# Sparse graph-attention tile loop: residual add, layer norm and softmax steps redistributed over PE, ACT and DVE, with the last mask scans retimed

A Trainium2 kernel in raw Bass, reviewed for correctness before it was run.

## The reference

~~~python
import numpy as np
import jax
import jax.numpy as jnp
def _softmax(x, axis=-1):
    return jax.nn.softmax(x, axis=axis)
def _gelu(x):
    return jax.nn.gelu(x, approximate=True)
def _silu(x):
    return jax.nn.silu(x)
def _sigmoid(x):
    return jax.nn.sigmoid(x)
def _layernorm(x, axis=-1, eps=1e-05):
    m = jnp.mean(x, axis=axis, keepdims=True)
    v = jnp.var(x, axis=axis, keepdims=True)
    return (x - m) / jnp.sqrt(v + eps)
def _scatter_add(tgt, idx, src, axis=0):
    return tgt.at[idx].add(src)
def _segment_sum(src, seg, n):
    return jax.ops.segment_sum(src, seg, n)
kernel_name = 'mk_adj_resnorm_d1_adj_r2_83be5f'
def setup_inputs(seed: int=0):
    np.random.seed(seed)
    _w = jnp.asarray
    def _rec_inputs():
        import jax
        import jax.numpy as jnp
        _gk = jax.random.key(seed)
        x = -0.0005207 + 1.001 * jax.random.normal(jax.random.fold_in(_gk, 1), (4096, 256), jnp.float32)
        _a = jax.random.bernoulli(jax.random.fold_in(_gk, 2), 0.000488281, (4096, 4096))
        _af = _a.astype(jnp.float32)
        adj = _af
        return (x, adj)
    x, adj = _rec_inputs()
    def _L0_gnn_setup():
        import jax, jax.numpy as jnp
        import numpy as np
        N = 2048
        INPUT_DIM = 256
        KEY_DIM = 64
        OUT_DIM = 256
        N_HEADS = 8
        def _xavier_normal(key, shape, gain):
            fan_in, fan_out = (shape[-2], shape[-1])
            std = gain * (2.0 / (fan_in + fan_out)) ** 0.5
            return jax.random.normal(key, shape, dtype=jnp.float32) * std
        key = jax.random.key(seed)
        kx, ka, kk, kq, kv, ko = jax.random.split(key, 6)
        gain = 2.0 ** 0.5
        node_matrix = jax.random.normal(kx, (N, INPUT_DIM), dtype=jnp.float32)
        adjacency_matrix = jax.random.randint(ka, (N, N), 0, 2).astype(jnp.float32)
        Wks = _xavier_normal(kk, (N_HEADS, INPUT_DIM, KEY_DIM), gain)
        Wqs = _xavier_normal(kq, (N_HEADS, INPUT_DIM, KEY_DIM), gain)
        Wvs = _xavier_normal(kv, (N_HEADS, INPUT_DIM, KEY_DIM), gain)
        Wo = _xavier_normal(ko, (N_HEADS, KEY_DIM, OUT_DIM), gain)
        return {'node_matrix': node_matrix, 'adjacency_matrix': adjacency_matrix, 'Wks': Wks, 'Wqs': Wqs, 'Wvs': Wvs, 'Wo': Wo}
    _L0_gnn_all = _L0_gnn_setup()
    _L0_gnn_in = {k: v for k, v in _L0_gnn_all.items() if k in ('Wks', 'Wqs', 'Wvs', 'Wo')}
    del _L0_gnn_all
    return {'x': x, 'adj': adj, 'L0_gnn_Wks': _L0_gnn_in['Wks'], 'L0_gnn_Wqs': _L0_gnn_in['Wqs'], 'L0_gnn_Wvs': _L0_gnn_in['Wvs'], 'L0_gnn_Wo': _L0_gnn_in['Wo']}
def reference(x, adj, L0_gnn_Wks, L0_gnn_Wqs, L0_gnn_Wvs, L0_gnn_Wo):
    import jax
    import jax.numpy as jnp
    def _L0_gnn_ref(node_matrix, adjacency_matrix, Wks, Wqs, Wvs, Wo):
        import jax, jax.numpy as jnp
        import numpy as np
        N = 2048
        INPUT_DIM = 256
        KEY_DIM = 64
        OUT_DIM = 256
        N_HEADS = 8
        def _xavier_normal(key, shape, gain):
            fan_in, fan_out = (shape[-2], shape[-1])
            std = gain * (2.0 / (fan_in + fan_out)) ** 0.5
            return jax.random.normal(key, shape, dtype=jnp.float32) * std
        n = adjacency_matrix.shape[0]
        adj = jnp.maximum(adjacency_matrix, jnp.eye(n, dtype=adjacency_matrix.dtype))
        keys = jnp.einsum('nj,hjk->hnk', node_matrix, Wks)
        queries = jnp.einsum('nj,hjk->hnk', node_matrix, Wqs)
        values = jnp.einsum('nj,hjk->hnk', node_matrix, Wvs)
        key_dim = Wks.shape[-1]
        atts = jnp.einsum('hqk,hmk->hqm', queries, keys) / key_dim ** 0.5
        atts = atts - 1e+16 * (1.0 - adj)[None, :, :]
        atts = jax.nn.softmax(atts, axis=-1)
        return jnp.einsum('hqm,hmk,hko->qo', atts, values, Wo)
    x = _layernorm(x + _L0_gnn_ref(x, adj, L0_gnn_Wks, L0_gnn_Wqs, L0_gnn_Wvs, L0_gnn_Wo), axis=-1)
    return x
_drawn_inputs = setup_inputs
def setup_inputs(seed=0):
    import zlib
    import numpy as np
    out = dict(_drawn_inputs(seed))
    spreads = {}
    factors = {}
    for name, (base, spread) in spreads.items():
        noise = np.random.default_rng([zlib.crc32(name.encode()), seed]).standard_normal(out[name].shape)
        drawn = base * np.exp(spread * noise) if base else spread * noise
        out[name] = jnp.asarray(drawn.astype(out[name].dtype))
    for name, factor in factors.items():
        out[name] = (out[name] * factor).astype(out[name].dtype)
    return out
~~~

## The kernel before

This version passed the check below.

Parts that the change does not touch are left out, as marked.

~~~python
import numpy as np
import concourse.bass as bass
from concourse import mybir
from contextlib import ExitStack
def graph_attention_resnorm_kernel(nc, x, adj, wks, wqs, wvs, wo, out):
    fp32 = mybir.dt.float32
    bf16 = mybir.dt.bfloat16
    i32 = mybir.dt.int32
    u32 = mybir.dt.uint32
    ALU = mybir.AluOpType
    ACT = mybir.ActivationFunctionType
    AX = mybir.AxisListType
    P = 128
    N, D = x.shape
    H, _, KD = wks.shape
    HK = H * KD
    T = N // P
    DC = D // P
    HC = HK // P
    EPS = 1e-5
    BIG = 1e16
    SCALE = float(KD) ** -0.5
    BANK = 512
    NB = N // BANK
    DIGITS = N // BANK
    KEY = BANK
    SEGS = 4
    SEG = BANK // SEGS
    LEVELS = 3
    BIAS = 127 * KEY
    NEAR = 16
    CAND = LEVELS * SEGS * 8
    GT = 16
    G = T // GT
    CAPS = [12, 5, 5, 4, 4, 4, 3, 3, 3, 3, 2, 2, 2, 2, 2, 1]
    LIMITS = [(0, 1, 12), (1, 3, 5), (3, 6, 4), (6, 10, 3), (10, 15, 2), (15, 16, 1)]
    ORDER = [15, 14, 13, 12, 11, 10, 9, 8, 7, 6, 0, 5, 4, 3, 2, 1] + [GT + i for i in (1, 2, 3, 4, 5, 6, 0, 7, 8, 9, 10, 11, 12, 13, 14, 15)]
    CAP = [CAPS[i % GT] for i in ORDER]
    SLOTS = 25
    def rooms():
        user = [-1] * SLOTS
        plan = []
        for t, c in enumerate(CAP):
            a = min(range(SLOTS - c + 1), key=lambda a: (max(user[a:a + c]), a))
            plan.append((a, max(user[a:a + c]) + 1))
            user[a:a + c] = [t] * c
        return plan
    ROOM = rooms()
    PIECE = 6
    TURNS, TILES, SCANS, BATCH = 4, 8, 6, 3
    EARLY = TURNS * SCANS
    BATCHES = [(a, min(BATCH, T - a)) for a in range(0, T, BATCH)]
    STEPS = 4 + 4 * LEVELS + 1 + 3 * BATCH + 3
    NBAD = 2 * len(BATCHES) + G * len(LIMITS)
    RING = 8
    SIDES = 4
    RESULTS = 6
    X_AHEAD = 2
    LAG = 7
    SORT_AT = 8
    ORDER_AT = 12
    LISTS_AT = 13
    HALF = N // 2
    kv = nc.dram_tensor("kv_table", (N, 2 * HK), fp32, kind="Internal").ap()
    order = nc.dram_tensor("order_table", (N, 1 + NEAR), i32, kind="Internal").ap()
    ctx = ExitStack()
    with ctx:
        def sb(name, shape, dt=fp32):
            return ctx.enter_context(nc.sbuf_tensor(name, shape, dt))
        def sem(name):
            return ctx.enter_context(nc.semaphore(name))
        ident = sb("ident", [P, P])
        digit = sb("digit", [P, DIGITS, P], bf16)
        column = sb("column", [2, BANK], bf16)
        column_lo = sb("column_lo", [1, BANK], bf16)
        ones2 = sb("ones2", [2, P], bf16)
        ones = sb("ones", [P, P], bf16)
        before = sb("before", [P, P], bf16)
        ones_f = sb("ones_f", [P, NEAR * GT])
        degrees = sb("degrees", [P, NEAR, GT])
        nodes = sb("nodes", [P, T], i32)
# ... lines 82 to 111 left out
        spent = row[:].rearrange("p b c -> p (b c)")
        prod = spent[:, 0:PIECE * HK].rearrange("p (a c) -> p a c", c=HK)
        xq = spent[:, PIECE * HK:PIECE * HK + RING * D].rearrange("p (u d) -> p u d", d=D)
        lg = sb("lg", [P, SIDES, CAPS[0], H])
        pr = sb("pr", [P, SIDES, CAPS[0], H])
        mx = sb("mx", [P, SIDES, H])
        sm = sb("sm", [P, SIDES, H])
        inv = sb("inv", [P, SIDES, H])
        o_sb = sb("o_sb", [P, HK])
        oT_sb = sb("oT_sb", [P, HC, P])
        joined_sb = sb("joined_sb", [P, RESULTS, D])
        st = sb("st", [P, SIDES, 6])
        mv4 = sb("mv4", [P, SIDES, 2])
        lnv = sb("lnv", [P, SIDES, 1])
        rs4 = sb("rs4", [P, SIDES, 1])
        logits = adj_sb[:, 0, :, :].rearrange("p h m -> p (h m)")
        kT = adj_sb[0:KD, 1, :, :].rearrange("p h m -> p (h m)")
        spare = arena[:].rearrange("p a c -> p (a c)")
        taken = [0]
        def carve(shape):
            n = int(np.prod(shape[1:]))
            v = spare[0:shape[0], taken[0]:taken[0] + n]
            taken[0] += n
            return v.rearrange("p (a c) -> p a c", c=shape[2]) if len(shape) == 3 else v
        vh = carve([P, T, KD])
        res = carve([P, T, D])
        woh = carve([KD, D])
        k_nat = carve([P, 4, KD])
        wqh = carve([P, DC, KD])
        x_nat = carve([P, D])
        x_natT = carve([P, DC, P])
        qT = carve([KD, P])
        pT = carve([P, 2, BANK])
        o_n = carve([P, KD])
        oT = carve([KD, P])
        nmax = sb("nmax", [P, 1])
# ... lines 148 to 153 left out
        banks = [ctx.enter_context(nc.psum_tensor(f"bank{i}", [P, BANK], fp32)) for i in range(8)]
        PACK, XT, KV = 0, 2, 4
        XQ_PS, OT_PS, Q_PS, O_PS, Y_PS = 2, 3, 4, 6, 7
# ... lines 157 to 187 left out
        xqT_ps = sem("xqT_ps")
        shifted = sem("shifted")
        xqT_ok = sem("xqT_ok")
        q_ps = sem("q_ps")
        weighted = sem("weighted")
        o_copied = sem("o_copied")
        oT_ps = sem("oT_ps")
        oT_copied = sem("oT_copied")
        y_ps = sem("y_ps")
        bad_ok = sem("bad_ok")
        bad_ps = sem("bad_ps")
        eps_ok = sem("eps_ok")
        exps = sem("exps")
        moments = sem("moments")
        ln_ok = sem("ln_ok")
        rs_ok = sem("rs_ok")
        base_ok = sem("base_ok")
        decoded = sem("decoded")
        named = sem("named")
        placed = sem("placed")
        mask_ok = sem("mask_ok")
        excess_ok = sem("excess_ok")
        scores = sem("scores")
        products = sem("products")
        masked = sem("masked")
        maxima = sem("maxima")
        sums = sem("sums")
        inverses = sem("inverses")
        probs = sem("probs")
        half_moments = sem("half_moments")
        bad_part = sem("bad_part")
        x_in = [sem(f"x_in{i}") for i in range(4)]
        adj_in = [sem(f"adj_in{i}") for i in range(2)]
        rows_out = [sem(f"rows_out{i}") for i in range(4)]
        kv_in = [sem(f"kv_in{i}") for i in range(RING)]
        xq_in = [sem(f"xq_in{i}") for i in range(RING)]
        given = [sem(f"given{i}") for i in range(RESULTS)]
# ... lines 225 to 280 left out
        def _(sp):
# ... lines 282 to 289 left out
            sp.dma_start(column[1:2, :], column_lo[0:1, :]).then_inc(column_in, 16)
            def load_adj(t, b, first=False):
                if not first:
                    sp.wait_ge(adj_used, t - 1)
                sp.dma_start(adj_sb[:, b, :, :].rearrange("p h m -> p (h m)"), adj_t[t, :, :]).then_inc(adj_in[b], 16)
            def store(n, b):
                sp.wait_ge(kv_copied, n * 2 + 2)
                sp.sem_inc(passed_sp, 1)
                sp.dma_start(kv_v[n, :, :], row[:, b, 0:2 * HK]).then_inc(rows_out[b], 16)
            def turn(i, first=False, last=False):
                for e in range(TILES):
                    n = i * TILES + e
# ... lines 302 to 312 left out
            def read_order(g):
                sp.wait_ge(order_out, (g + 1) * (16 * GT))
                sp.dma_start(srt[:, g * GT:(g + 1) * GT, :], order_g[g, :, :, :]).then_inc(order_in, 16)
            every_turn(sp, turn, lambda: None)
            for n in (T - 2, T - 1):
# ... lines 318 to 349 left out
        def _(pool):
            nc.gpsimd.memset(ident[:], 0.0).then_inc(ident_zero, 1)
            nc.gpsimd.iota(column[0:1, :], [[256, BANK // 256], [0, 256]], base=0, channel_multiplier=0,
                           allow_small_or_imprecise_dtypes=True).then_inc(column_ok, 1)
            nc.gpsimd.iota(column_lo[:], [[0, BANK // 256], [1, 256]], base=0, channel_multiplier=0,
                           allow_small_or_imprecise_dtypes=True).then_inc(column_ok, 1)
            pool.wait_ge(ident_zero, 1)
            nc.gpsimd.affine_select(out=ident[:], in_=ident[:], compare_op=ALU.not_equal, fill=1.0, base=0,
                                    pattern=[[-1, P]], channel_multiplier=1).then_inc(ident_ok, 1)
            nc.gpsimd.memset(before[:], 0.0).then_inc(before_zero, 1)
            nc.gpsimd.memset(ones[:], 1.0).then_inc(sort_consts, 1)
            nc.gpsimd.iota(degrees[:], [[-1, NEAR], [0, GT]], base=NEAR, channel_multiplier=0,
                           allow_small_or_imprecise_dtypes=True).then_inc(sort_consts, 1)
            nc.gpsimd.iota(nodes[:], [[P, T]], base=0, channel_multiplier=1).then_inc(sort_consts, 1)
            pool.wait_ge(before_zero, 1)
            nc.gpsimd.affine_select(out=before[:], in_=before[:], compare_op=ALU.is_gt, fill=-1.0, base=0,
                                    pattern=[[1, P]], channel_multiplier=-1).then_inc(sort_consts, 1)
            nc.gpsimd.memset(arena[:], 0.0).then_inc(arena_zero, 1)
            pool.wait_ge(arena_zero, 1)
            def write_order(g):
                pool.wait_ge(rank_ok, g + 1)
                for i in range(g * GT, (g + 1) * GT):
                    nc.gpsimd.indirect_dma_start(order[:, :], bass.IndirectOffsetOnAxis(ap=rank[:, i:i + 1], axis=0),
                                                 rec[:, i, :], None).then_inc(order_out, 16)
            write_order(0)
            for b in range(4):
                pool.wait_ge(rows_out[b], 16 * (T // 4))
            def fetch_x(t):
                place = ORDER[t]
                pool.wait_ge(near_ok, t // GT + 1)
                if t >= RING:
                    pool.wait_ge(joined, t - RING + 1)
                nc.gpsimd.indirect_dma_start(xq[:, t % RING, :], None, x[:, :],
                                             bass.IndirectOffsetOnAxis(ap=near[:, place, 0:1], axis=0)).then_inc(xq_in[t % RING], 16)
            def fetch(t):
                place = ORDER[t]
                if ROOM[t][1]:
                    pool.wait_ge(pv_ps, ROOM[t][1])
                for a in range(CAP[t]):
                    nc.gpsimd.indirect_dma_start(gathered(t)[:, a, :], None, kv[:, :],
                                                 bass.IndirectOffsetOnAxis(ap=near[:, place, 1 + a:2 + a], axis=0),
                                                 bounds_check=N - 1, oob_is_err=False).then_inc(kv_in[t % RING], 16)
            def give(t):
                pool.wait_ge(normed, t + 1)
                nc.gpsimd.indirect_dma_start(out[:, :], bass.IndirectOffsetOnAxis(ap=near[:, ORDER[t], 0:1], axis=0),
                                             joined_sb[:, t % RESULTS, :], None).then_inc(given[t % RESULTS], 16)
            for t in range(X_AHEAD):
                fetch_x(t)
# ... lines 398 to 406 left out
            for b in range(RESULTS):
                pool.wait_ge(given[b], 16 * len(range(b, T, RESULTS)))
            pool.sem_inc(sparse_done, 1)
        @block.tensor
        def _(pe):
            pe.wait_ge(ident_ok, 1)
            pe.wait_ge(digits_ok, 2 + DIGITS)
            pe.wait_ge(w_in, 16 * 2 * DC)
            def pack(t, b, first=False):
                pe.wait_ge(diag_ok, t + 1)
                if not first:
# ... lines 418 to 423 left out
                last.then_inc(adj_used, 1)
                nc.tensor.matmul(packed_ps, ones2[:], column[:], start=False, stop=True).then_inc(packed, 1)
            def project(n, b, x_loads, first=False):
                pe.wait_ge(x_in[b], x_loads * 16)
                for c in range(DC):
# ... lines 429 to 439 left out
            def places(g):
# ... lines 441 to 443 left out
                nc.tensor.matmul(banks[PACK][:, NEAR * GT:2 * NEAR * GT], before[:], flat, start=True,
                                 stop=True).then_inc(place_ps, 1)
            def turn(i, first=False, last=False):
                for e in range(TILES):
                    project(i * TILES + e, e % 4, i * (TILES // 4) + e // 4 + 1, first=(first and e < 2))
# ... lines 449 to 460 left out
            def turned(t):
                pe.wait_ge(xq_in[t % RING], (t // RING + 1) * 16)
                for c in range(DC):
                    last = nc.tensor.transpose(banks[XQ_PS][:, c * P:(c + 1) * P], xq[:, t % RING, c * P:(c + 1) * P], ident[:])
                last.then_inc(xqT_ps, 1)
            def query(t):
                if t >= 2:
                    pe.wait_ge(shifted, t - 1)
                pe.wait_ge(xqT_ok, t + 1)
                for c in range(DC):
                    last = nc.tensor.matmul(banks[Q_PS + t % 2][:], xT[:, 0, c, :], w[:, c, 2 * HK:],
                                            start=(c == 0), stop=(c == DC - 1))
                last.then_inc(q_ps, 1)
            def accumulate(t):
                pe.wait_ge(weighted, t + 1)
                v = gathered(t)
                for a in range(CAP[t]):
                    last = nc.tensor.matmul(banks[O_PS][:], ident[:], v[:, a, HK:], start=(a == 0), stop=(a == CAP[t] - 1))
                last.then_inc(pv_ps, 1)
            def turn_sum(t):
                pe.wait_ge(o_copied, t + 1)
                for k in range(HC):
                    last = nc.tensor.transpose(banks[OT_PS][:, k * P:(k + 1) * P], o_sb[:, k * P:(k + 1) * P], ident[:])
                last.then_inc(oT_ps, 1)
            def project_sum(t):
                if t:
                    pe.wait_ge(joined, t)
                pe.wait_ge(oT_copied, t + 1)
                for k in range(HC):
                    last = nc.tensor.matmul(banks[Y_PS][:, 0:D], oT_sb[:, k, :], wo_sb[:, k, :],
                                            start=(k == 0), stop=(k == HC - 1))
                last.then_inc(y_ps, 1)
            pe.wait_ge(wq_in, 16 * DC)
            pe.wait_ge(wo_in, 16)
            pe.wait_ge(kv_copied, 2 * T)
            for t in range(2):
                turned(t)
                query(t)
            turned(2)
            for v in range(T + 1):
                if v:
                    accumulate(v - 1)
                if v + 2 < T:
                    query(v + 2)
                if EARLY + v < T:
                    pack(EARLY + v, (EARLY + v) % 2)
                if v == SORT_AT:
                    places(1)
                if v:
# ... lines 510 to 514 left out
            pe.wait_ge(bad_ok, 1)
            nc.tensor.matmul(banks[PACK][:, 0:NBAD], ones_f[:, 0:P], bad[:], start=True, stop=True).then_inc(bad_ps, 1)
            pe.wait_ge(flag_ok, 1)
            crowded = pe.value_load(flag[0:1, 0:1], min_val=0, max_val=1 << 20)
            pe.wait_ge(sparse_done, 1)
            with pe.If(crowded > 0):
                for count in (g_head_done, g_kT_ps, g_qT_ps, g_pT_ps, g_pv, g_s_ps):
                    pe.sem_inc(count, 1)
                with pe.Fori(0, H) as h:
# ... lines 524 to 533 left out
                    with pe.Fori(0, T) as t:
# ... lines 535 to 547 left out
                        for c in range(NB):
# ... lines 549 to 552 left out
                            nc.tensor.matmul(banks[2 + c % 2][:], qT[:], kT[:, c * BANK:(c + 1) * BANK],
                                             start=True, stop=True).then_inc(g_s_ps, 1)
                        pe.wait_ge(g_exp, n + 1)
                        pe.wait_ge(g_o, n + 1)
# ... lines 557 to 571 left out
                        pe.sem_inc(passed_pe, 1)
                        nc.tensor.transpose(banks[1][0:KD, 0:P], o_n[:], ident[:]).then_inc(g_oT_ps, 1)
                        pe.wait_ge(g_oT_ok, n + 1)
                        pe.wait_ge(g_res, n + 1)
                        nc.tensor.matmul(banks[7][:, 0:D], oT[:], woh[:], start=True, stop=True).then_inc(g_head_done, 1)
        @block.scalar
        def _(act):
            nc.scalar.preload_act_table_set("natural_log_exp_and_others")
            def turn(i, first=False, last=False):
                for e in range(TILES):
                    n = i * TILES + e
# ... lines 583 to 589 left out
                    for j in range(2):
                        act.wait_ge(kv_ps, n * 2 + j + 1)
                        nc.scalar.copy(row[:, e % 4, j * HK:(j + 1) * HK], banks[KV + 2 * (e % 2) + j][:]).then_inc(kv_copied, 1)
            every_turn(act, turn, lambda: None)
            act.wait_ge(eps_ok, 1)
            def turned(t):
                act.wait_ge(xqT_ps, t + 1)
                if t == 0:
                    act.wait_ge(kv_ps, 2 * T)
                nc.scalar.copy(xT[:, 0, :, :], banks[XQ_PS][:, 0:D].rearrange("p (c q) -> p c q", c=DC)).then_inc(xqT_ok, 1)
            def weights(t):
                s = t % SIDES
                act.wait_ge(shifted, t + 1)
                nc.scalar.activation(pr[:, s, 0:CAP[t], :], lg[:, s, 0:CAP[t], :], ACT.Exp).then_inc(exps, 1)
            def copies(t):
                act.wait_ge(pv_ps, t + 1)
                nc.scalar.copy(o_sb[:], banks[O_PS][:]).then_inc(o_copied, 1)
                act.wait_ge(oT_ps, t + 1)
                nc.scalar.copy(oT_sb[:].rearrange("p c q -> p (c q)"), banks[OT_PS][:]).then_inc(oT_copied, 1)
            def deviation(t):
                s = t % SIDES
                act.wait_ge(moments, t + 1)
                nc.scalar.activation(lnv[:, s, :], mv4[:, s, 1:2], ACT.Ln, bias=eps[:, 0:1]).then_inc(ln_ok, 1)
                act.wait_ge(ln_ok, t + 1)
                nc.scalar.activation(rs4[:, s, :], lnv[:, s, :], ACT.Exp, scale=-0.5).then_inc(rs_ok, 1)
            for t in range(3):
                turned(t)
            for v in range(T + 2):
                if v < T:
                    weights(v)
                if 1 <= v <= T:
                    copies(v - 1)
                if v + 3 < T:
                    turned(v + 3)
                if v >= 2:
                    deviation(v - 2)
            act.wait_ge(flag_ok, 1)
            crowded = act.value_load(flag[0:1, 0:1], min_val=0, max_val=1 << 20)
            act.wait_ge(sparse_done, 1)
            with act.If(crowded > 0):
                for count in (g_kT_ok, g_pT_ok):
                    act.sem_inc(count, 1)
                with act.Fori(0, H) as h:
                    with act.Fori(0, NB) as b:
                        act.wait_ge(g_kT_ps, h * NB + b + 1 + 1)
                        act.wait_ge(g_head_done, h * T + 1)
                        nc.scalar.copy(kT[:, bass.ds(b * BANK, BANK)], banks[0][0:KD, :]).then_inc(g_kT_ok, 1)
                    with act.Fori(0, T) as t:
                        n = h * T + t
                        act.wait_ge(g_qT_ps, n + 1 + 1)
                        nc.scalar.copy(x_natT[:].rearrange("p c q -> p (c q)"), banks[1][:, 0:D]).then_inc(g_xT_ok, 1)
                        act.wait_ge(g_q_ps, n + 1)
                        act.wait_ge(g_s_ps, n * NB + 1)
                        nc.scalar.copy(qT[:], banks[0][0:KD, 0:P]).then_inc(g_qT_ok, 1)
                        act.wait_ge(g_max, n + 1)
                        nc.scalar.activation(logits[:], logits[:], ACT.Exp, bias=nmax[:, 0:1],
                                             accum_out=rsum[:, 0:1]).then_inc(g_exp, 1)
                        for c in range(NB):
# ... lines 648 to 650 left out
                            else:
                                act.wait_ge(g_pv, n * NB + c - 1 + 1)
                            nc.scalar.copy(pT[:, c % 2, :], banks[4 + c % 2][:]).then_inc(g_pT_ok, 1)
                        act.wait_ge(g_oT_ps, n + 1)
                        nc.scalar.copy(oT[:], banks[1][0:KD, 0:P]).then_inc(g_oT_ok, 1)
                act.wait_ge(eps_ok, 1)
                with act.Fori(0, T) as t:
                    act.wait_ge(g_mv, t + 1)
                    nc.scalar.activation(std[:], mv[:, 1:2], ACT.Sqrt, bias=eps[:, 0:1]).then_inc(g_std, 1)
        @block.vector
        def _(dve):
# ... lines 662 to 665 left out
            for k in range(DIGITS):
                nc.vector.tensor_scalar(digit[:, k, :], ident[:], float(KEY << k), None, ALU.mult).then_inc(digits_ok, 1)
            nc.vector.memset(base[:], 0.0).then_inc(base_ok, 1)
            dve.wait_ge(sort_consts, 4)
            nc.vector.tensor_copy(rec[:, :, 0], nodes[:]).then_inc(named, 1)
            def itself(t, b, loads):
                dve.wait_ge(adj_in[b], loads * 16)
                d = adj_sb[:, b, :, :].rearrange("p h m -> p (h m)")[:, bass.ds(t * P, P)]
                nc.vector.tensor_tensor(d, d, ident[:], ALU.max).then_inc(diag_ok, 1)
            def largest(t, b, j):
                dve.wait_ge(packed, t + 1)
                dve.sem_inc(passed_dve, 1)
                for e in range(SEGS):
                    last = nc.vector.max(keys[:, j, e * 8:(e + 1) * 8], banks[PACK + b][:, e * SEG:(e + 1) * SEG])
                last.then_inc(keys_ok, 1)
            def decode(i, size=BATCH):
                n = [0]
                of = slice(0, size)
# ... lines 684 to 687 left out
                def settle():
                    dve.wait_ge(decoded, i * STEPS + n[0])
                dve.wait_ge(keys_ok, i * BATCH + size)
                count(nc.vector.tensor_scalar(col[:, of], keys[:, of], KEY - 1, None, ALU.bitwise_and))
                count(nc.vector.tensor_scalar(bits[:, of], keys[:, of], KEY.bit_length() - 1, None, ALU.logical_shift_right))
# ... lines 693 to 724 left out
                assert n[0] == STEPS - 3 * (BATCH - size)
            def count_degrees(g):
                done = [(i + 1) * STEPS - 3 * (BATCH - size) for i, (a, size) in enumerate(BATCHES) if a < (g + 1) * GT]
                dve.wait_ge(decoded, done[-1])
                nc.vector.tensor_tensor(onehot[:], degree[:, g * GT:(g + 1) * GT].unsqueeze(1).to_broadcast([P, NEAR, GT]),
                                        degrees[:], ALU.is_equal).then_inc(onehot_ok, 1)
            def find_places(g):
# ... lines 732 to 737 left out
                nc.vector.tensor_tensor_scan(flat, ones_f[:, 0:n], banks[PACK][:, 0:n], base[:, 0:1], ALU.mult,
                                             ALU.add).then_inc(placed, 1)
                settled(1)
                nc.vector.tensor_scalar(base[:], base[:], float(GT * P), None, ALU.add).then_inc(base_ok, 1)
                nc.vector.tensor_tensor(flat, flat, banks[PACK][:, n:2 * n], ALU.add).then_inc(placed, 1)
                settled(2)
                nc.vector.tensor_tensor(flat, flat, onehot[:].rearrange("p d t -> p (d t)"), ALU.mult).then_inc(placed, 1)
                settled(3)
                dve.wait_ge(named, 1)
                with nc.allow_low_precision(reason="whole numbers below N"):
                    nc.vector.tensor_reduce(rank[:, g * GT:(g + 1) * GT], place[:].rearrange("p d t -> p t d"), AX.X,
                                            ALU.add).then_inc(rank_ok, 1)
            def lists(g):
                ts = slice(g * GT, (g + 1) * GT)
                dve.wait_ge(order_in, g * 16 + 16)
                nc.vector.scalar_tensor_tensor(out=near[:, ts, :], in0=srt[:, ts, :], scalar=-1.0, in1=srt[:, ts, :],
                                               op0=ALU.mult, op1=ALU.max).then_inc(near_ok, 1)
                nc.vector.tensor_scalar(mask[:, ts, :], srt[:, ts, 1:], 0.0, -BIG, ALU.is_lt, ALU.mult).then_inc(mask_ok, 1)
                for n, (t0, t1, c) in enumerate(LIMITS):
                    k = g * len(LIMITS) + n
                    nc.vector.tensor_reduce(excess[:, k:k + 1], srt[:, g * GT + t0:g * GT + t1, 1 + c], AX.X,
                                            ALU.max).then_inc(excess_ok, 1)
            def scan(i, j, last=False):
                itself(i * SCANS + j + 1, (j + 1) % 2, i * (SCANS // 2) + (j + 1) // 2 + 1)
                largest(i * SCANS + j, j % 2, j % BATCH)
            def turn(i, first=False, last=False):
                for j in range(SCANS):
                    scan(i, j)
# ... lines 766 to 775 left out
            def score(t):
                s = t % SIDES
                c = CAP[t]
                k = gathered(t)[:, :, 0:HK]
                q = banks[Q_PS + t % 2][:]
                dve.wait_ge(q_ps, t + 1)
                dve.wait_ge(kv_in[t % RING], 16 * sum(CAP[t % RING:t + 1:RING]))
                done = sum(-(-CAP[i] // PIECE) for i in range(t))
                for a in range(0, c, PIECE):
                    b = min(a + PIECE, c)
                    if done:
                        dve.wait_ge(scores, done)
                    done += 1
                    nc.vector.tensor_tensor(prod[:, 0:b - a, :], k[:, a:b, :], q.unsqueeze(1).to_broadcast([P, b - a, HK]),
                                            ALU.mult).then_inc(products, 1)
                    dve.wait_ge(products, done)
                    nc.vector.tensor_reduce(lg[:, s, a:b, :], prod[:, 0:b - a, :].rearrange("p c (h k) -> p c h k", h=H),
                                            AX.X, ALU.add).then_inc(scores, 1)
                l = lg[:, s, 0:c, :]
                dve.wait_ge(mask_ok, t // GT + 1)
                dve.wait_ge(scores, done)
                nc.vector.scalar_tensor_tensor(out=l, in0=l, scalar=SCALE,
                                               in1=mask[:, ORDER[t], 0:c].unsqueeze(2).to_broadcast([P, c, H]),
                                               op0=ALU.mult, op1=ALU.add).then_inc(masked, 1)
                dve.wait_ge(masked, t + 1)
                nc.vector.tensor_reduce(mx[:, s, :], l.rearrange("p c h -> p h c"), AX.X, ALU.max).then_inc(maxima, 1)
                dve.wait_ge(maxima, t + 1)
                nc.vector.tensor_tensor(l, l, mx[:, s, :].unsqueeze(1).to_broadcast([P, c, H]),
                                        ALU.subtract).then_inc(shifted, 1)
            def weigh(t):
                s = t % SIDES
                c = CAP[t]
                val4 = gathered(t)[:, :, HK:].rearrange("p c (h k) -> p c h k", h=H)
                p = pr[:, s, 0:c, :]
                dve.wait_ge(exps, t + 1)
                nc.vector.tensor_reduce(sm[:, s, :], p.rearrange("p c h -> p h c"), AX.X, ALU.add).then_inc(sums, 1)
                dve.wait_ge(sums, t + 1)
                nc.vector.reciprocal(inv[:, s, :], sm[:, s, :]).then_inc(inverses, 1)
                dve.wait_ge(inverses, t + 1)
                nc.vector.tensor_tensor(p, p, inv[:, s, :].unsqueeze(1).to_broadcast([P, c, H]), ALU.mult).then_inc(probs, 1)
                dve.wait_ge(probs, t + 1)
                nc.vector.tensor_tensor(val4, val4, p.unsqueeze(3).to_broadcast([P, c, H, KD]), ALU.mult).then_inc(weighted, 1)
            def join(t):
                s = t % SIDES
                r = t % RESULTS
                dve.wait_ge(y_ps, t + 1)
                if t >= RESULTS:
                    dve.wait_ge(given[r], 16 * (t // RESULTS))
                nc.vector.tensor_tensor(joined_sb[:, r, :], banks[Y_PS][:, 0:D], xq[:, t % RING, :], ALU.add).then_inc(joined, 1)
                dve.wait_ge(joined, t + 1)
                nc.vector.bn_stats(st[:, s, :], joined_sb[:, r, :]).then_inc(half_moments, 1)
                dve.wait_ge(half_moments, t + 1)
                nc.vector.bn_aggr(mv4[:, s, :], st[:, s, :]).then_inc(moments, 1)
            def norm(t):
                s = t % SIDES
                r = t % RESULTS
                dve.wait_ge(rs_ok, t + 1)
                dve.wait_ge(moments, t + 1)
                nc.vector.tensor_scalar(joined_sb[:, r, :], joined_sb[:, r, :], mv4[:, s, 0:1], rs4[:, s, 0:1],
                                        ALU.subtract, ALU.mult).then_inc(normed, 1)
            for v in range(T + 3):
                if v < T:
                    score(v)
                if 1 <= v <= T:
                    weigh(v - 1)
                if 2 <= v <= T + 1:
                    join(v - 2)
                if v >= 3:
                    norm(v - 3)
                t = EARLY + v
                if t < T:
                    if t + 1 < T:
                        itself(t + 1, (t + 1) % 2, (t + 1) // 2 + 1)
                    largest(t, t % 2, t % BATCH)
                    if t % BATCH == BATCH - 1 or t == T - 1:
                        decode(t // BATCH, t % BATCH + 1)
                if t == T - 1:
                    count_degrees(1)
                if v == SORT_AT:
                    find_places(1)
                if v == LISTS_AT:
                    lists(1)
            dve.wait_ge(excess_ok, G * len(LIMITS))
            nc.vector.tensor_scalar(bad[:, 0:len(BATCHES)], crowd[:, 0:len(BATCHES)], 1.0, None, ALU.is_ge).then_inc(bad_part, 1)
            nc.vector.tensor_scalar(bad[:, len(BATCHES):2 * len(BATCHES)], crowd[:, len(BATCHES):], 0.0, None,
                                    ALU.is_gt).then_inc(bad_part, 1)
            dve.wait_ge(bad_part, 2)
            nc.vector.tensor_scalar(bad[:, 2 * len(BATCHES):], excess[:], 0.0, None, ALU.is_ge).then_inc(bad_ok, 1)
            dve.wait_ge(bad_ps, 1)
            with nc.allow_low_precision(reason="a count"):
                nc.vector.tensor_reduce(flag[:], banks[PACK][:, 0:NBAD], AX.X, ALU.add).then_inc(flag_ok, 1)
            dve.wait_ge(flag_ok, 1)
            crowded = dve.value_load(flag[0:1, 0:1], min_val=0, max_val=1 << 20)
            dve.wait_ge(sparse_done, 1)
            with dve.If(crowded > 0):
# ... lines 871 to 873 left out
                with dve.Fori(0, H) as h:
                    with dve.Fori(0, T) as t:
                        n = h * T + t
                        dve.wait_ge(g_adj_in, (n + 1) * 16)
                        nc.vector.tensor_tensor(logits[:, bass.ds(t * P, P)], logits[:, bass.ds(t * P, P)], ident[:],
                                                ALU.max).then_inc(g_diag, 1)
                        dve.wait_ge(g_diag, n + 1)
                        nc.vector.tensor_scalar(logits[:], logits[:], -1.0, BIG, ALU.add, ALU.mult).then_inc(g_bias, 1)
                        dve.wait_ge(g_bias, n + 1)
                        for c in range(NB):
                            dve.wait_ge(g_s_ps, n * NB + c + 1 + 1)
                            piece = logits[:, c * BANK:(c + 1) * BANK]
                            nc.vector.scalar_tensor_tensor(out=piece, in0=banks[2 + c % 2][:], scalar=SCALE, in1=piece,
                                                           op0=ALU.mult, op1=ALU.add).then_inc(g_logits, 1)
                        dve.wait_ge(g_logits, (n + 1) * NB + 1)
                        nc.vector.tensor_reduce(nmax[:], logits[:], AX.X, ALU.max, negate=True).then_inc(g_max, 1)
                        dve.wait_ge(g_exp, n + 1)
                        nc.vector.reciprocal(rinv[:], rsum[:]).then_inc(g_rinv, 1)
                        dve.wait_ge(g_rinv, n + 1)
                        dve.wait_ge(g_pv, (n + 1) * NB + 1)
                        nc.vector.tensor_scalar(o_n[:], banks[6][:, 0:KD], rinv[:, 0:1], None, ALU.mult).then_inc(g_o, 1)
                        dve.wait_ge(g_head_done, n + 1 + 1)
                        r = res[:, bass.ds(t, 1), :].rearrange("p a d -> p (a d)")
                        nc.vector.tensor_tensor(r, r, banks[7][:, 0:D], ALU.add).then_inc(g_res, 1)
                dve.wait_ge(g_res, H * T + 1)
                with dve.Fori(0, T) as t:
                    r = res[:, bass.ds(t, 1), :].rearrange("p a d -> p (a d)")
                    nc.vector.bn_stats(stats[:], r).then_inc(g_stats, 1)
                    dve.wait_ge(g_stats, t + 1)
                    dve.sem_inc(passed_dve, 1)
                    nc.vector.bn_aggr(mv[:], stats[:]).then_inc(g_mv, 1)
                    dve.wait_ge(g_std, t + 1)
                    nc.vector.reciprocal(rstd[:], std[:]).then_inc(g_rstd, 1)
                    dve.wait_ge(g_rstd, t + 1)
                    dve.wait_ge(g_mv, t + 1)
                    nc.vector.tensor_scalar(r, r, mv[:, 0:1], rstd[:, 0:1], ALU.subtract, ALU.mult).then_inc(g_ln, 1)
_INS = ['x', 'adj', 'L0_gnn_Wks', 'L0_gnn_Wqs', 'L0_gnn_Wvs', 'L0_gnn_Wo']
def kernel(**inputs):
# ... lines 912 to 917 left out
    for name in _INS:
        a = _np.ascontiguousarray(inputs[name])
        arrays[f"in_{name}_dram"] = a
        args.append(nc.dram_tensor(f"in_{name}_dram", a.shape, _mybir.dt.from_np(a.dtype), kind="ExternalInput").ap())
    shape = inputs['x'].shape
    args.append(nc.dram_tensor("out_0_dram", shape, _mybir.dt.float32, kind="ExternalOutput").ap())
# ... lines 924 to 927 left out
~~~

## The change

The change relieves VectorE in the per-tile loop. The residual is added on TensorE by an identity matmul that opens the output projection's PSUM group. ScalarE evacuates that sum and applies the layer norm as one scale-and-bias activation. On VectorE, the softmax steps of tile t and of tile t-1 are interleaved in `soften`, so that each waits less on its own previous result. The remaining adjacency scans run one trip later, and `SORT_AT` moves to 9 to follow them.

~~~diff
--- before.py
+++ after.py
@@ -56,9 +56,9 @@
     SIDES = 4
     RESULTS = 6
     X_AHEAD = 2
     LAG = 7
-    SORT_AT = 8
+    SORT_AT = 9
     ORDER_AT = 12
     LISTS_AT = 13
     HALF = N // 2
     kv = nc.dram_tensor("kv_table", (N, 2 * HK), fp32, kind="Internal").ap()
@@ -123,8 +123,10 @@
         st = sb("st", [P, SIDES, 6])
         mv4 = sb("mv4", [P, SIDES, 2])
         lnv = sb("lnv", [P, SIDES, 1])
         rs4 = sb("rs4", [P, SIDES, 1])
+        less = sb("less", [P, SIDES, 1])
+        shift = sb("shift", [P, SIDES, 1])
         logits = adj_sb[:, 0, :, :].rearrange("p h m -> p (h m)")
         kT = adj_sb[0:KD, 1, :, :].rearrange("p h m -> p (h m)")
         spare = arena[:].rearrange("p a c -> p (a c)")
         taken = [0]
@@ -200,8 +202,10 @@
         exps = sem("exps")
         moments = sem("moments")
         ln_ok = sem("ln_ok")
         rs_ok = sem("rs_ok")
+        less_ok = sem("less_ok")
+        shift_ok = sem("shift_ok")
         base_ok = sem("base_ok")
         decoded = sem("decoded")
         named = sem("named")
         placed = sem("placed")
@@ -377,9 +381,9 @@
             def fetch_x(t):
                 place = ORDER[t]
                 pool.wait_ge(near_ok, t // GT + 1)
                 if t >= RING:
-                    pool.wait_ge(joined, t - RING + 1)
+                    pool.wait_ge(y_ps, t - RING + 1)
                 nc.gpsimd.indirect_dma_start(xq[:, t % RING, :], None, x[:, :],
                                              bass.IndirectOffsetOnAxis(ap=near[:, place, 0:1], axis=0)).then_inc(xq_in[t % RING], 16)
             def fetch(t):
                 place = ORDER[t]
@@ -484,12 +488,13 @@
                 last.then_inc(oT_ps, 1)
             def project_sum(t):
                 if t:
                     pe.wait_ge(joined, t)
+                nc.tensor.matmul(banks[Y_PS][:, 0:D], ident[:], xq[:, t % RING, :], start=True, stop=False)
                 pe.wait_ge(oT_copied, t + 1)
                 for k in range(HC):
                     last = nc.tensor.matmul(banks[Y_PS][:, 0:D], oT_sb[:, k, :], wo_sb[:, k, :],
-                                            start=(k == 0), stop=(k == HC - 1))
+                                            start=False, stop=(k == HC - 1))
                 last.then_inc(y_ps, 1)
             pe.wait_ge(wq_in, 16 * DC)
             pe.wait_ge(wo_in, 16)
             pe.wait_ge(kv_copied, 2 * T)
@@ -605,25 +610,40 @@
                 act.wait_ge(pv_ps, t + 1)
                 nc.scalar.copy(o_sb[:], banks[O_PS][:]).then_inc(o_copied, 1)
                 act.wait_ge(oT_ps, t + 1)
                 nc.scalar.copy(oT_sb[:].rearrange("p c q -> p (c q)"), banks[OT_PS][:]).then_inc(oT_copied, 1)
-            def deviation(t):
+            def join(t):
+                r = t % RESULTS
+                act.wait_ge(y_ps, t + 1)
+                if t >= RESULTS:
+                    act.wait_ge(given[r], 16 * (t // RESULTS))
+                nc.scalar.copy(joined_sb[:, r, :], banks[Y_PS][:, 0:D]).then_inc(joined, 1)
+            def norm(t):
                 s = t % SIDES
+                r = t % RESULTS
                 act.wait_ge(moments, t + 1)
                 nc.scalar.activation(lnv[:, s, :], mv4[:, s, 1:2], ACT.Ln, bias=eps[:, 0:1]).then_inc(ln_ok, 1)
+                nc.scalar.activation(less[:, s, :], mv4[:, s, 0:1], ACT.Copy, scale=-1.0).then_inc(less_ok, 1)
                 act.wait_ge(ln_ok, t + 1)
                 nc.scalar.activation(rs4[:, s, :], lnv[:, s, :], ACT.Exp, scale=-0.5).then_inc(rs_ok, 1)
+                act.wait_ge(less_ok, t + 1)
+                act.wait_ge(rs_ok, t + 1)
+                nc.scalar.activation(shift[:, s, :], less[:, s, :], ACT.Copy, scale=rs4[:, s, 0:1]).then_inc(shift_ok, 1)
+                act.wait_ge(shift_ok, t + 1)
+                nc.scalar.activation(joined_sb[:, r, :], joined_sb[:, r, :], ACT.Identity, bias=shift[:, s, 0:1],
+                                     scale=rs4[:, s, 0:1]).then_inc(normed, 1)
             for t in range(3):
                 turned(t)
             for v in range(T + 2):
                 if v < T:
                     weights(v)
                 if 1 <= v <= T:
                     copies(v - 1)
+                    join(v - 1)
                 if v + 3 < T:
                     turned(v + 3)
                 if v >= 2:
-                    deviation(v - 2)
+                    norm(v - 2)
             act.wait_ge(flag_ok, 1)
             crowded = act.value_load(flag[0:1, 0:1], min_val=0, max_val=1 << 20)
             act.wait_ge(sparse_done, 1)
             with act.If(crowded > 0):
@@ -790,68 +810,68 @@
                                             ALU.mult).then_inc(products, 1)
                     dve.wait_ge(products, done)
                     nc.vector.tensor_reduce(lg[:, s, a:b, :], prod[:, 0:b - a, :].rearrange("p c (h k) -> p c h k", h=H),
                                             AX.X, ALU.add).then_inc(scores, 1)
-                l = lg[:, s, 0:c, :]
-                dve.wait_ge(mask_ok, t // GT + 1)
-                dve.wait_ge(scores, done)
-                nc.vector.scalar_tensor_tensor(out=l, in0=l, scalar=SCALE,
-                                               in1=mask[:, ORDER[t], 0:c].unsqueeze(2).to_broadcast([P, c, H]),
-                                               op0=ALU.mult, op1=ALU.add).then_inc(masked, 1)
-                dve.wait_ge(masked, t + 1)
-                nc.vector.tensor_reduce(mx[:, s, :], l.rearrange("p c h -> p h c"), AX.X, ALU.max).then_inc(maxima, 1)
-                dve.wait_ge(maxima, t + 1)
-                nc.vector.tensor_tensor(l, l, mx[:, s, :].unsqueeze(1).to_broadcast([P, c, H]),
-                                        ALU.subtract).then_inc(shifted, 1)
+            def soften(t):
+                if t < T:
+                    s = t % SIDES
+                    c = CAP[t]
+                    l = lg[:, s, 0:c, :]
+                    dve.wait_ge(mask_ok, t // GT + 1)
+                    dve.wait_ge(scores, sum(-(-CAP[i] // PIECE) for i in range(t + 1)))
+                    nc.vector.scalar_tensor_tensor(out=l, in0=l, scalar=SCALE,
+                                                   in1=mask[:, ORDER[t], 0:c].unsqueeze(2).to_broadcast([P, c, H]),
+                                                   op0=ALU.mult, op1=ALU.add).then_inc(masked, 1)
+                if t:
+                    s1 = (t - 1) % SIDES
+                    c1 = CAP[t - 1]
+                    p = pr[:, s1, 0:c1, :]
+                    dve.wait_ge(exps, t)
+                    nc.vector.tensor_reduce(sm[:, s1, :], p.rearrange("p c h -> p h c"), AX.X, ALU.add).then_inc(sums, 1)
+                if t < T:
+                    dve.wait_ge(masked, t + 1)
+                    nc.vector.tensor_reduce(mx[:, s, :], l.rearrange("p c h -> p h c"), AX.X, ALU.max).then_inc(maxima, 1)
+                if t:
+                    dve.wait_ge(sums, t)
+                    nc.vector.reciprocal(inv[:, s1, :], sm[:, s1, :]).then_inc(inverses, 1)
+                if t < T:
+                    dve.wait_ge(maxima, t + 1)
+                    nc.vector.tensor_tensor(l, l, mx[:, s, :].unsqueeze(1).to_broadcast([P, c, H]),
+                                            ALU.subtract).then_inc(shifted, 1)
+                if t:
+                    dve.wait_ge(inverses, t)
+                    nc.vector.tensor_tensor(p, p, inv[:, s1, :].unsqueeze(1).to_broadcast([P, c1, H]),
+                                            ALU.mult).then_inc(probs, 1)
             def weigh(t):
-                s = t % SIDES
                 c = CAP[t]
                 val4 = gathered(t)[:, :, HK:].rearrange("p c (h k) -> p c h k", h=H)
-                p = pr[:, s, 0:c, :]
-                dve.wait_ge(exps, t + 1)
-                nc.vector.tensor_reduce(sm[:, s, :], p.rearrange("p c h -> p h c"), AX.X, ALU.add).then_inc(sums, 1)
-                dve.wait_ge(sums, t + 1)
-                nc.vector.reciprocal(inv[:, s, :], sm[:, s, :]).then_inc(inverses, 1)
-                dve.wait_ge(inverses, t + 1)
-                nc.vector.tensor_tensor(p, p, inv[:, s, :].unsqueeze(1).to_broadcast([P, c, H]), ALU.mult).then_inc(probs, 1)
                 dve.wait_ge(probs, t + 1)
-                nc.vector.tensor_tensor(val4, val4, p.unsqueeze(3).to_broadcast([P, c, H, KD]), ALU.mult).then_inc(weighted, 1)
-            def join(t):
+                nc.vector.tensor_tensor(val4, val4, pr[:, t % SIDES, 0:c, :].unsqueeze(3).to_broadcast([P, c, H, KD]),
+                                        ALU.mult).then_inc(weighted, 1)
+            def row_moments(t):
                 s = t % SIDES
-                r = t % RESULTS
-                dve.wait_ge(y_ps, t + 1)
-                if t >= RESULTS:
-                    dve.wait_ge(given[r], 16 * (t // RESULTS))
-                nc.vector.tensor_tensor(joined_sb[:, r, :], banks[Y_PS][:, 0:D], xq[:, t % RING, :], ALU.add).then_inc(joined, 1)
                 dve.wait_ge(joined, t + 1)
-                nc.vector.bn_stats(st[:, s, :], joined_sb[:, r, :]).then_inc(half_moments, 1)
+                nc.vector.bn_stats(st[:, s, :], joined_sb[:, t % RESULTS, :]).then_inc(half_moments, 1)
                 dve.wait_ge(half_moments, t + 1)
                 nc.vector.bn_aggr(mv4[:, s, :], st[:, s, :]).then_inc(moments, 1)
-            def norm(t):
-                s = t % SIDES
-                r = t % RESULTS
-                dve.wait_ge(rs_ok, t + 1)
-                dve.wait_ge(moments, t + 1)
-                nc.vector.tensor_scalar(joined_sb[:, r, :], joined_sb[:, r, :], mv4[:, s, 0:1], rs4[:, s, 0:1],
-                                        ALU.subtract, ALU.mult).then_inc(normed, 1)
-            for v in range(T + 3):
+            for v in range(T + 2):
+                t = EARLY + v
                 if v < T:
                     score(v)
+                if t < T and v:
+                    itself(t, t % 2, t // 2 + 1)
+                if v <= T:
+                    soften(v)
                 if 1 <= v <= T:
                     weigh(v - 1)
-                if 2 <= v <= T + 1:
-                    join(v - 2)
-                if v >= 3:
-                    norm(v - 3)
-                t = EARLY + v
-                if t < T:
-                    if t + 1 < T:
-                        itself(t + 1, (t + 1) % 2, (t + 1) // 2 + 1)
-                    largest(t, t % 2, t % BATCH)
-                    if t % BATCH == BATCH - 1 or t == T - 1:
-                        decode(t // BATCH, t % BATCH + 1)
-                if t == T - 1:
-                    count_degrees(1)
+                if 2 <= v:
+                    row_moments(v - 2)
+                if v and t - 1 < T:
+                    largest(t - 1, (t - 1) % 2, (t - 1) % BATCH)
+                    if t % BATCH == 0 or t == T:
+                        decode((t - 1) // BATCH, (t - 1) % BATCH + 1)
+                    if t == T:
+                        count_degrees(1)
                 if v == SORT_AT:
                     find_places(1)
                 if v == LISTS_AT:
                     lists(1)
~~~

## The check

The check is the build for the chip, then a run in the instruction-level simulator with its race detector on. The run must end, and the outputs must be finite and agree with the reference within bounds. The ways it can end:

A. it passes
B. a data race: two accesses to the same memory (SBUF, PSUM or DRAM) that nothing orders, a PSUM bank conflict among them
C. a semaphore race: a wait that different increments can meet, or an increment or clear that is not ordered with a wait and can change what the wait sees
D. deadlock or hang: instructions wait on each other for ever, whether the build finds the cycle, the simulator stops, or the run times out
E. NaN or inf turns up in an output or on the way
F. wrong values: finite, but they differ from the reference by more than the check allows
G. a read of memory that was never written or still holds another tile's data, or an access out of bounds
H. the build refuses the kernel: no space, an operand or instruction that the hardware rules do not allow, or a check of the builder such as low-precision accumulation
I. the chip stops the program with an error

## The review, before the run

Sizes: T = 32, EARLY = 24, RING = 8, RESULTS = 6, SIDES = 4, LAG = 7. Part of the Pool and PE loops is not shown. Their order is inferred from what is.

**Y bank (7).** PE writes it and ACT reads it. The identity matmul uses `start=True, stop=False`, and the four `oT_sb` matmuls use `start=False`. PE issues nothing else between them, so the written-bits set by the first matmul make the rest accumulate. Reuse is guarded by `pe.wait_ge(joined, t)`, which now counts ACT's copy. At t = 0, `pe.wait_ge(kv_copied, 2 * T)` covers the bank's earlier use as a KV bank.

**xq ring.** DVE no longer reads it. The readers are PE's `turned(t)` and the identity matmul. `fetch_x` waits `y_ps >= t - RING + 1`, which the last matmul of `project_sum(t-8)` raises, after both reads in PE order. PE already waited on `xq_in` in `turned(t)`.

**joined_sb.** ACT `join(t)` waits `given[r] >= 16 * (t // 6)`, so `give(t-6)` has landed. `bn_stats` waits `joined`. The in-place Identity waits `moments`, which follows `half_moments`. `give` waits `normed`. Each `given[r]` has only one DMA in flight.

**mv4 and st at distance 4.** `row_moments(t+4)` waits `joined >= t+5`. ACT raises that after `norm(t)`, which waited `moments`, `ln_ok` and `less_ok`. The old reads are therefore finished.

**less, shift, rs4, lnv.** These are ACT only. Every read after a write has its wait (`ln_ok`, `less_ok`, `rs_ok`, `shift_ok`). The rewrite of `rs4` and `shift` four tiles later has no direct wait on `normed`. However, Exp(t+4) first waits for Ln(t+4), which follows Identity(t) in ACT's FIFO. The passing version relies on the same in-order completion elsewhere, for example one `keys_ok` for four `max` instructions.

**soften.** `masked`, `sums`, `maxima`, `inverses` and `probs` are each raised once per tile and waited before use. At t = 0 only the first half runs, and at t = 32 only the second. `weigh(v-1)` waits `probs >= v`, reached in `soften(v)`. The `scores` count is the former `done`. `lg[s]` is rewritten only after `exps` has covered its reader.

**Scans.** `itself` runs 25..31 at v = 1..7, and number 24 was done by the last early scan. `largest` runs 24..31 at v = 1..8. `decode` fires at t = 27, 30 and 32 with sizes 3, 3 and 2, as before. `pack(24+v)` needs `itself(24+v)`, which is earlier in the same DVE trip than the `weigh` PE has already waited for. It also reuses the bank of `largest(22+v)`, done at DVE trip v-1. `count_degrees(1)` is at v = 8. `places(1)` and `find_places(1)` are at v = 9. Pool's second order write (`ORDER_AT`, 12) and `lists(1)` (13) still come later.

**Deadlock.** This deserves the least trust, since ACT now blocks on `y_ps` and `given`.
- ACT trip v: `copies(v-1)` raises `oT_copied` v, then `join(v-1)` needs `project_sum(v-1)`. That needs `joined` v-1 from the previous ACT trip and, if `turned(v+3)` comes first on PE, only a Pool fetch.
- `query(v+2)` on PE needs ACT's `turned(v+2)`, from trip v-1.
- `norm(v-2)` needs DVE trip v, whose `row_moments(v-2)` needs `joined` v-1. That is already raised.
- `join(t)` at trip t+1 needs `give(t-6)`, Pool's iteration t+1, which needs `norm(t-6)` from ACT trip t-4. The `fetch(t+1)` ahead of it can wait at most for `accumulate(t-1)`, because a wait on tile t would already have hung the old loop.
- `fetch_x(16)` needs `lists(1)` in DVE trip 13. That trip needs `joined` 12 from ACT trip 12, hence `give(5)` in Pool iteration 12. No cycle.
- Tail: `join(31)` at ACT trip 32, `row_moments(31)` at DVE trip 33, `norm(31)` at ACT trip 33. All are within `range(T + 2)`.

**Build.** There are two new 16-byte-per-partition tensors and two semaphores. The SBUF total is not fully visible but the addition is tiny. Copy with a per-partition scale and Identity with scale and bias fit ACTIVATE's form. The Trainium skill's "ScalarE: Activation LUTs" lists copy and identity in every table set, so the preloaded set still serves.

**Numerics.** `rs*x + (-mean*rs)` equals `(x-mean)*rs` up to fp32 rounding. An identity matmul in fp32 was already used in `accumulate`.

Chances: A 0.86, B 0.05, C 0.01, D 0.03, E 0.005, F 0.015, G 0.005, H 0.02, I 0.005.

Forecast: A

## The result

The version passed the check.

## Why

The version passed. No run shown leaves out part of the change, so the reasons below come from the code. The slips named are not run.

**Residual in the Y bank.** PE opens the group with `ident[:], xq[:, t % RING, :], start=True, stop=False`, and the `oT_sb` matmuls follow with `start=False`. The Trainium skill's "PSUM — Partial Sum Buffer" says a matmul with the start flag clears the written-bits of its bank and overwrites, and later matmuls add where the bit is set. One group uses this bank at a time. On a chip, had `start=(k == 0)` stayed in the loop, its first matmul would have discarded the residual, giving finite but wrong values.

**Reuse of that bank.** `pe.wait_ge(joined, t)` stands before the identity matmul, and `joined` is now raised by ACT's copy out of the bank.

**The xq ring.** DVE's read in the old `join` is gone. The remaining readers are PE's `turned(t)` and the identity matmul. The last matmul of the group raises `y_ps`, and matmuls complete in program order, so `pool.wait_ge(y_ps, t - RING + 1)` covers both reads. Had the add stayed on DVE, the same wait would have let Pool overwrite a row still to be read.

**joined_sb.** ACT waits `given[r]` before it refills a slot, DVE waits `joined` before `bn_stats`, and ACT waits `moments` before it normalises in place. `give` waits `normed`, now raised by the Identity activation. Six slots serve both ACT's refill and its in-place normalisation, and each `given[r]` has one DMA in flight.

**Four-deep side buffers.** `mv4[t % 4]` is rewritten by `row_moments(t + 4)`, which needs `joined` at t + 5. ACT raises that in `join(t + 4)`, issued after `norm(t)`, which has waited `ln_ok` and `less_ok`. The rewrite of `shift` and `rs4` has no wait on `normed`. Exp of tile t + 4 waits for Ln of tile t + 4, which stands after Identity of tile t in ACT's order. The race detector raised nothing there.

**Softmax in two halves.** In `soften`, each of `masked`, `sums`, `maxima`, `inverses` and `probs` is raised once per tile, and the reader of each result waits for its count. Trip 0 runs only the first half and trip 32 only the second, so each count ends at 32.

**Late scans.** `itself` covers tiles 25 to 31 in trips 1 to 7, and `largest` tiles 24 to 31 in trips 1 to 8. `decode` fires at t = 27, 30 and 32 with 3, 3 and 2 tiles. `count_degrees(1)` lands in trip 8, one later than before, and `SORT_AT = 9` moves the sort with it. Leaving 8 would still put `find_places(1)` after `count_degrees(1)` in DVE's order, so this constant looks like a matter of stalling.

**Waiting cycles.** In ACT's trip v, `join(v-1)` stands before `turned(v+3)` and `norm(v-2)`. It needs `project_sum(v-1)`, whose inputs are `oT_copied` from `copies(v-1)` just above it and `joined` from ACT's previous trip. `norm(v-2)` needs `row_moments(v-2)`, whose `joined` count came one trip earlier. The run ended, so no cycle closes for this input.

**Not settled.** The PE and Pool lines that place `project_sum` and `give` are left out, so that part of the ordering is inferred. Whether the change is faster is not shown, and the pass does not show that the dense fallback ran.

## On a chip

The bounds on a chip are open. The residual now passes through an fp32 identity matmul, and nothing shown says how exactly silicon returns it; the Ln and Exp values come from tables that the Trainium skill's "ScalarE: Activation LUTs" describes as inside an error budget, not fp32-exact. The rewrite of `shift` and `rs4` rests on ACT finishing in program order, which the code assumes and nothing shown tests on a chip.

## The review in hindsight

The forecast was right. The deciding work was to follow ACT's waits: `join` on `y_ps` and `given`, then `norm` on `moments`, each traced to an increment on another engine whose own needs are met by an earlier ACT trip or an earlier line of the same ACT trip. The tail was counted as well, down to trip 33 under `range(T + 2)`.

The review also found a reuse with no direct wait, `rs4` and `shift` four tiles on, and closed it by ACT's order through `ln_ok`.

The step "a wait on tile t would already have hung the old loop" was given without its reason. It holds. In DVE's order `score(t + 1)` stands before `weigh(t)`, so a `fetch(t + 1)` that waited for `accumulate(t)` would hold up the score that the weighing follows. The `rooms()` plan could also have been counted: tile 10, with 12 slots, starts at slot 0 and waits for `pv_ps` at 7, so `accumulate(6)`.

The position of `give` in Pool's loop was inferred from `LAG`, and the review said that part of the loop is not shown.

## What to carry to other kernels

When a step moves to another engine, list every semaphore it raised and recheck each waiter: the count must still come after the last read it is taken to cover. When a term is folded into an accumulation group, check that, where the group has the bank to itself, exactly one matmul opens it and that the wait for the bank's last reader stands before that matmul. When a loop is retimed, recount the first and last trips and compare each buffer's depth with the new distance between its writer and reader.
